# A change to a kernel

A Trainium2 kernel in Tile for eight cores. Each change is traced through the code before it is run; then its result is given, and at the end why.

## The inputs

From the reference program:

~~~python
kernel_name = 'mk_seq_postln_d2_jaxref_r8_36e66a'
~~~

The reference program's inputs, by name, type and shape, before any split over the cores:

~~~text
L0_attn_x: bfloat16 [4, 512, 512]
L0_attn_Wqkv: bfloat16 [512, 384]
L0_attn_bqkv: bfloat16 [384]
L0_attn_Wo: bfloat16 [128, 512]
L0_attn_bo: bfloat16 [512]
L0_ffn_gate_w: bfloat16 [2048, 512]
L0_ffn_gate_scale: bfloat16 [2048, 1]
L0_ffn_up_w: bfloat16 [2048, 512]
L0_ffn_up_scale: bfloat16 [2048, 1]
L0_ffn_down_w: bfloat16 [512, 2048]
L0_ffn_down_scale: bfloat16 [512, 1]
L1_attn_Wqkv: bfloat16 [512, 384]
L1_attn_bqkv: bfloat16 [384]
L1_attn_Wo: bfloat16 [128, 512]
L1_attn_bo: bfloat16 [512]
L1_ffn_w1: bfloat16 [1376, 512]
L1_ffn_w2: bfloat16 [1376, 512]
L1_ffn_w3: bfloat16 [512, 1376]
~~~

## The kernel

This version passes the check below.

~~~python
import math
import concourse.bass as bass
from concourse import mybir
from concourse.libnrt import PhysicalAddress, get_dma_mask_from_physical, logical_to_physical_core_id
from concourse.masks import make_identity
A = mybir.AluOpType
AF = mybir.ActivationFunctionType
AX = mybir.AxisListType
BF = mybir.dt.bfloat16
F32 = mybir.dt.float32
I16 = mybir.dt.int16
I32 = mybir.dt.int32
EIGHT = ("core_a", "core_b", "hbm")
NF4 = [-1.0, -0.6961928009986877, -0.5250730514526367, -0.39491748809814453, -0.28444138169288635,
       -0.18477343022823334, -0.09105003625154495, 0.0, 0.07958029955625534, 0.16093020141124725,
       0.24611230194568634, 0.33791524171829224, 0.44070982933044434, 0.5626170039176941,
       0.7229568362236023, 1.0]
BOUNDS = [(a + b) * 0.5 for a, b in zip(NF4[:-1], NF4[1:])]
NSCALE = 32766.0
def _bf(v):
    import numpy as np
    u = np.array([v], np.float32).view(np.uint32).astype(np.uint64)
    u = ((u + 0x7FFF + ((u >> 16) & 1)) >> 16) << 16
    return float(u.astype(np.uint32).view(np.float32)[0])
def _chain(codes):
    steps, acc = [], 0.0
    for c in codes:
        d = _bf(_bf(c) - acc)
        steps.append(d)
        acc = _bf(acc + d)
    return steps
def input_shard_spec():
    return {
        "L0_attn_x": (("core_a", "core_b"), None, None),
        "L0_ffn_gate_w": (EIGHT, None),
        "L0_ffn_gate_scale": (EIGHT, None),
        "L0_ffn_up_w": (EIGHT, None),
        "L0_ffn_up_scale": (EIGHT, None),
        "L0_ffn_down_w": (None, EIGHT),
        "L1_ffn_w1": (None, EIGHT),
        "L1_ffn_w2": (None, EIGHT),
        "L1_ffn_w3": (EIGHT, None),
    }
def kernel(tc, ins, outs):
    nc = tc.nc
    E = mybir.EngineType
    with tc.sbuf_pool(name="cst", bufs=1) as cp, tc.sbuf_pool(name="wk", bufs=2) as wk, tc.sbuf_pool(name="hp", bufs=1) as hp, \
            tc.psum_pool(name="ps", bufs=2) as ps, \
            tc.manual_schedule(engines={E.PE, E.Activation, E.DVE, E.Pool, E.SP}):
        _body(tc, nc, ins, outs, cp, wk, hp, ps)
def _body(tc, nc, ins, outs, cp, wk, hp, ps):
    V, S, P, T = nc.vector, nc.scalar, nc.gpsimd, nc.tensor
    out = outs[0][:, :, :].rearrange("b s d -> (b s) d")
    G = [list(range(8))]
    SC = 1.0 / math.sqrt(128.0)
    def ct(shape, dt, name):
        return cp.tile(shape, dt, name=name)
    def bank(tag, dt=F32):
        return ps.tile([128, 512] if dt == F32 else [128, 1024], dt, name=tag, tag=tag)
    xa = ct([128, 4, 512], BF, "xa")
    x_d = ins["L0_attn_x"][0, :, :].rearrange("(h p j) c -> p h (j c)", h=2, p=128, j=2)
    xv = xa[:].rearrange("p (h j) c -> p h (j c)", h=2)
    gud = ct([128, 3, 1024], BF, "gud")
    gw = gud[:, 0, :].rearrange("p (a b) -> p a b", a=2)
    uw = gud[:, 1, :].rearrange("p (a b) -> p a b", a=2)
    dw = gud[:, 2, :].rearrange("p (a b) -> p a b", a=4)
    wqkv = [ct([128, 4, 384], BF, f"wqkv{l}") for l in range(2)]
    wo = [ct([128, 512], BF, f"wo{l}") for l in range(2)]
    bqkv = [ct([128, 3], BF, f"bqkv{l}") for l in range(2)]
    bob = [ct([128, 512], BF, f"bob{l}") for l in range(2)]
    gsc = ct([128, 3, 4], BF, "gsc")
    nf = ct([128, 33, 64], BF, "nf")
    part = ct([128, 4], F32, "part")
    pall = [ct([128, 8, 2], F32, f"pall{h}") for h in range(2)]
    wz = ct([128, 128], BF, "wz")
    V.memset(wz[:], 0.0)
    def warm(n, tag="o"):
        pt = bank(tag)
        for _ in range(n):
            T.matmul(pt[:], lhsT=wz[:], rhs=wz[:].unsqueeze(1).to_broadcast([128, 4, 128]), start=True, stop=True)
    zero = ct([128, 1], F32, "zero")
    junk = ct([128, 1], BF, "junk")
    guT = [ct([128, 2, 4, 128], BF, f"guT{j}") for j in range(2)]
    guA = [ct([128, 8, 2, 4, 128], BF, f"guA{j}") for j in range(2)]
    dT = ct([128, 2, 512], BF, "dT")
    dA = ct([128, 8, 2, 512], BF, "dA")
    w12A = ct([128, 8, 1376], BF, "w12A")
    w3A = ct([128, 8, 11, 64], BF, "w3A")
    kv = ct([128, 512], BF, "kv")
    kvr = ct([128, 512], BF, "kvr")
    yo = [ct([128, 512], BF, f"yo{i}") for i in range(2)]
    g0 = guA[0][:].rearrange("p r m c h -> p (r m c h)")
    yA = [g0[:, 4096 * i:4096 * (i + 1)].rearrange("p (r d) -> p r d", r=8) for i in range(2)]
    shared = [*pall, guA[0], guA[1], dA, w12A, w3A, kvr]
    with tc.collective(replica_groups=G, shared_outs=[t[:] for t in shared], sems=13) as cc:
        P.memset(nf[:, 10:11, :], 0.0)
        P.memset(nf[:, 21:22, :], 0.0)
        P.memset(nf[:, 32:33, :], 0.0)
        P.memset(gsc[:, 0:2, 2:4], 0.0)
        w3T = ct([128, 11, 64], BF, "w3T")
        P.memset(w3T[96:128, 10, :], 0.0)
        mhalf = ct([128, 1], F32, "mhalf")
        P.memset(mhalf[:], -0.5)
        ident = ct([128, 128], BF, "ident")
        make_identity(nc, ident[:])
        ones = ct([128, 128], F32, "ones")
        P.memset(ones[:], 1.0)
        V.memset(zero[:], 0.0)
        V.memset(part[:, 3:4], 0.0)
        bqf = [ct([128, 3], F32, f"bqf{l}") for l in range(2)]
        sp = ct([128, 3, 4], F32, "sp")
        sn = ct([128, 3, 4], F32, "sn")
        def load_wqkv(l):
            nc.sync.dma_start(out=wqkv[l][:], in_=ins[f"L{l}_attn_Wqkv"][:, :].rearrange("(k p) f -> p k f", p=128))
        def load_wo(l):
            nc.sync.dma_start(out=wo[l][:], in_=ins[f"L{l}_attn_Wo"][:, :])
            nc.sync.dma_start(out=bob[l][:], in_=ins[f"L{l}_attn_bo"][:].unsqueeze(0).to_broadcast([128, 512]))
        def load_b(l, eng):
            with nc.allow_non_contiguous_dma(reason="small bias"):
                eng.dma_start(out=bqkv[l][:], in_=ins[f"L{l}_attn_bqkv"][:].rearrange("(k p) -> p k", p=128))
        nc.sync.dma_start(out=gw[:], in_=ins["L0_ffn_gate_w"][:, :].rearrange("(j p) d -> p j d", p=128))
        nc.sync.dma_start(out=uw[:], in_=ins["L0_ffn_up_w"][:, :].rearrange("(j p) d -> p j d", p=128))
        sp_pid = nc.sync.partition_id()
        half = sp_pid % 2
        nc.sync.dma_start(out=xv[:, 0:1, :], in_=x_d[:, bass.ds(half, 1), :])
        nc.sync.dma_start(out=xv[:, 1:2, :], in_=x_d[:, bass.ds(1 - half, 1), :])
        load_wqkv(0)
        nc.sync.dma_start(out=dw[:], in_=ins["L0_ffn_down_w"][:, :].rearrange("(b p) h -> p b h", p=128))
        with nc.allow_non_contiguous_dma(reason="small scales"):
            S.dma_start(out=gsc[:, 0, 0:2], in_=ins["L0_ffn_gate_scale"][:, :].rearrange("(j p) o -> p (j o)", p=128))
            S.dma_start(out=gsc[:, 1, 0:2], in_=ins["L0_ffn_up_scale"][:, :].rearrange("(j p) o -> p (j o)", p=128))
            S.dma_start(out=gsc[:, 2, 0:4], in_=ins["L0_ffn_down_scale"][:, :].rearrange("(j p) o -> p (j o)", p=128))
        load_b(0, S)
        load_wo(0)
        for w, key in ((0, "L1_ffn_w1"), (1, "L1_ffn_w2")):
            src = ins[key][:, :]
            nc.sync.dma_start(out=nf[:, 11 * w:11 * w + 10, :], in_=src[0:1280, :].rearrange("(t p) d -> p t d", t=10))
            nc.sync.dma_start(out=nf[0:96, 11 * w + 10, :], in_=src[1280:1376, :])
        w3f = ins["L1_ffn_w3"][:, :].rearrange("(pr two) h -> pr (two h)", two=2)
        for g in range(4):
            n = min(704, 2752 - 704 * g)
            nc.sync.dma_start(out=nf[32 * g:32 * g + 32, 22:33, :].rearrange("p a b -> p (a b)")[:, 0:n],
                              in_=w3f[:, 704 * g:704 * g + n])
        load_b(1, nc.sync)
        load_wqkv(1)
        load_wo(1)
        def evac_bias(dst, src, bias, eng):
            if eng == "s":
                S.activation(out=dst, in_=src, func=AF.Identity, bias=bias)
            else:
                V.tensor_scalar(out=dst, in0=src, scalar1=bias, scalar2=None, op0=A.add)
        def copy(dst, src, eng):
            if eng == "s":
                S.activation(out=dst, in_=src, func=AF.Copy)
            else:
                V.tensor_copy(dst, src)
        sems = list(cc.sems)
        def bcast(dst, src, rep, sizes=None):
            s = sems.pop(0)
            inc = cc.remote_dma_broadcast_einops(dst, src, remote_sem=s, repeat=rep, sizes=sizes)
            cc.wait_inc(s, inc, acquire=[dst])
        def peer(arm, rank):
            phys = logical_to_physical_core_id(arm.logical - arm.logical % 8 + rank, arm.node_id_4)
            return PhysicalAddress.from_phys(phys, node_id=arm.node_id_4), get_dma_mask_from_physical(arm.pa.phys, phys)
        def pair_swap(dst, src):
            s = sems.pop(0)
            for arm in tc.SwitchCoreId([mybir.EngineType.Pool]):
                pa, mask = peer(arm, arm.logical % 8 ^ 1)
                cc.remote_dma(dst, src, remote_sem=s, pid=pa.pnc, routing_id=pa.rid, dma_engine_mask=mask)
                cc.wait_inc(s, mask.bit_count(), acquire=[dst])
        def gather(dst, src):
            halves = [(range(1, 4), sems.pop(0)), (range(4, 8), sems.pop(0))]
            for arm in tc.SwitchCoreId([mybir.EngineType.Pool]):
                me = arm.logical % 8
                for ranks, s in halves:
                    if me in ranks:
                        pa, mask = peer(arm, 0)
                        cc.remote_dma(dst[:, me, :], src, remote_sem=s, pid=pa.pnc, routing_id=pa.rid, dma_engine_mask=mask)
                    if not me:
                        n = sum(peer(arm, r)[1].bit_count() for r in ranks)
                        cc.wait_inc(s, n, acquire=[dst[:, ranks[0]:ranks[-1] + 1, :]])
        am = ct([128, 33], F32, "am")
        rv = ct([128, 33], F32, "rv")
        actq = []
        def fillA(n):
            for _ in range(n):
                if actq:
                    actq.pop(0)()
        def absmax(c):
            s = slice(11 * c, 11 * c + 11)
            V.tensor_reduce(out=am[:, s], in_=nf[:, s, :], axis=AX.X, op=A.max, apply_absolute_value=True)
            V.tensor_scalar(out=rv[:, s], in0=am[:, s], scalar1=1e-30, scalar2=1.0 / NSCALE, op0=A.max, op1=A.mult)
            V.reciprocal(rv[:, s], rv[:, s])
        nis, done = {}, [0, 0, 0]
        def scale_in(c):
            nis[c] = wk.tile([128, 704], I16, name="ni")
            def one(t):
                S.activation(out=nis[c][:, t * 64:(t + 1) * 64], in_=nf[:, 11 * c + t, :], func=AF.Copy, scale=rv[:, 11 * c + t:11 * c + t + 1])
                done[c] += 1
            actq.extend([lambda t=t: one(t) for t in range(11)])
        NEG = list(zip(range(6, -1, -1), _chain(NF4[6::-1])))
        POS = list(zip(range(7, 15), _chain(NF4[8:])))
        halfsum = {}
        def nf4():
            nacc = pacc = None
            while done[0] < 11:
                fillA(1)
            for k in range(8):
                if k == 4:
                    absmax(2)
                    yield 1000
                if k < 7:
                    i, d = NEG[k]
                    t = wk.tile([128, 704], BF, name="nt", bufs=5)
                    V.tensor_scalar(out=t[:], in0=nis[0][:], scalar1=BOUNDS[i] * NSCALE, scalar2=d, op0=A.is_le, op1=A.mult)
                    if nacc is None:
                        nacc = t
                    else:
                        a2 = wk.tile([128, 704], BF, name="na")
                        P.tensor_tensor(out=a2[:], in0=nacc[:], in1=t[:], op=A.add)
                        nacc = a2
                    yield 255
                i, d = POS[k]
                t = wk.tile([128, 704], BF, name="pa") if pacc is None else wk.tile([128, 704], BF, name="pt", bufs=1)
                V.tensor_scalar(out=t[:], in0=nis[0][:], scalar1=BOUNDS[i] * NSCALE, scalar2=d, op0=A.is_gt, op1=A.mult)
                if pacc is None:
                    pacc = t
                    yield 255
                else:
                    a2 = wk.tile([128, 704], BF, name="pa")
                    V.tensor_tensor(out=a2[:], in0=pacc[:], in1=t[:], op=A.add)
                    pacc = a2
                    yield 750
            halfsum["sum"] = sm = wk.tile([128, 704], BF, name="nsum", bufs=1)
            P.tensor_tensor(out=sm[:], in0=pacc[:], in1=nacc[:], op=A.add)
        def nf4_join():
            sm = halfsum["sum"]
            def one(t):
                S.activation(out=wq[0][:, t, :], in_=sm[:, t * 64:(t + 1) * 64], func=AF.Copy, scale=am[:, t:t + 1])
            actq.extend([lambda t=t: one(t) for t in range(11)])
        masks = {1: [], 2: []}
        steps = [(i, d, A.is_le) for i, d in zip(range(6, -1, -1), _chain(NF4[6::-1]))]
        steps += [(i, d, A.is_gt) for i, d in zip(range(7, 15), _chain(NF4[8:]))]
        total = {1: 6, 2: 6}
        accs = {}
        slots = []
        def dead():
            xTf, xaf, wqf = (a[:].rearrange("p a b -> p (a b)") for a in (xT, xa, wqkv[0]))
            gf = gud[:].rearrange("p a b -> p (a b)")
            slots.extend(gf[:, 704 * k:704 * (k + 1)] for k in range(4))
            slots.extend(a[:, 704 * k:704 * (k + 1)] for a in (xTf, xaf, wqf) for k in range(2))
        def mask_steps(c, pairs, quads):
            while done[c] < 11:
                fillA(1)
            first, pairsum = None, []
            for n, (i, d, op) in enumerate(steps):
                while not slots:
                    yield 1 << 30
                t = slots.pop(0)
                V.tensor_scalar(out=t, in0=nis[c][:], scalar1=BOUNDS[i] * NSCALE, scalar2=d, op0=op, op1=A.mult)
                yield 255
                if n >= 2 * pairs:
                    masks[c].append(t)
                elif first is None:
                    first = t
                else:
                    V.tensor_tensor(out=first, in0=first, in1=t, op=A.add)
                    pairsum.append(first)
                    if len(pairsum) == 2 and quads:
                        a, b = pairsum
                        P.tensor_tensor(out=a, in0=a, in1=b, op=A.add)
                        slots.append(b)
                        masks[c].append(a)
                        pairsum.clear()
                        quads -= 1
                    elif not quads:
                        masks[c].append(pairsum.pop())
                    slots.append(t)
                    first = None
                    yield 435
        def accumulate(c, n):
            for _ in range(n):
                if c not in accs:
                    accs[c] = [bank("u"), bank("g"), 0] if c == 1 else [bank("o"), bank("tp"), 0]
                acc = accs[c]
                k = acc[2]
                acc[2] += 1
                while not masks[c]:
                    fill(1)
                t = masks[c].pop(0)
                T.matmul(acc[0][:], lhsT=ident[:], rhs=t[:, 0:512], start=k == 0, stop=k == total[c] - 1)
                T.matmul(acc[1][:, 0:192], lhsT=ident[:], rhs=t[:, 512:704], start=k == 0, stop=k == total[c] - 1)
                slots.append(t)
        def scaled(c, h):
            a, b = ((0, 8), (8, 11))[h]
            V.tensor_tensor(out=wq[c][:, a:b, :], in0=blocks(accs[c][h][:, 0:(b - a) * 64]),
                            in1=am[:, 11 * c + a:11 * c + b].unsqueeze(2).to_broadcast([128, b - a, 64]), op=A.mult)
        wq = [ct([128, 11, 64], BF, f"wq{c}") for c in range(3)]
        w3q = wq[2]
        wT = {}
        def finish12(c, t0, n, tag):
            if t0 == 0:
                wT[c] = wk.tile([64, 1376], BF, name="wT")
            pt = bank(tag, BF)
            cols = 0
            for t in range(t0, t0 + n):
                r = 128 if t < 10 else 96
                T.transpose(pt[0:64, cols:cols + r], wq[c][0:r, t, :], ident[0:r, 0:r])
                cols += r
            S.activation(out=wT[c][:, t0 * 128:t0 * 128 + cols], in_=pt[0:64, 0:cols], func=AF.Copy)
        def trans12(c, tag="tp"):
            finish12(c, 0, 8, tag)
            finish12(c, 8, 3, tag)
        def send12(c):
            bcast(w12A[:, 4 * c:4 * c + 4, :], wT[c][:], "R (i q) f -> S (R q) i f", {"i": 4, "q": 16})
        def finish3():
            pts = [bank("tp") for _ in range(2)]
            ptv = [p[:].rearrange("p (t two pr) -> p t two pr", pr=32, two=2) for p in pts]
            w3qf = w3q[:].rearrange("p a b -> p (a b)")
            for g, f0, n, odd, h0 in ((0, 0, 704, 0, 0), (1, 0, 672, 0, 704), (1, 672, 32, 1, 0), (2, 0, 704, 1, 32), (3, 0, 640, 1, 736)):
                s = slice(32 * g, 32 * g + 32)
                f, h = f0, h0
                while f < f0 + n:
                    p = h % 128
                    m = min({0: 128, 32: 32, 64: 64, 96: 32}[p], f0 + n - f)
                    T.matmul(ptv[h // 1024][p:p + m, h // 128 % 8, odd, :], lhsT=w3qf[:, f:f + m], rhs=ident[:, s], start=True, stop=True)
                    f, h = f + m, h + m
            w3v = w3T[:].rearrange("p t (pr two) -> p t two pr", two=2)
            S.activation(out=w3v[:, 0:8, 0, :], in_=ptv[0][:, :, 0, :], func=AF.Copy)
            S.activation(out=w3v[:, 0:8, 1, :], in_=ptv[0][:, :, 1, :], func=AF.Copy)
            S.activation(out=w3v[:, 8:10, :, :], in_=ptv[1][:, 0:2, :, :], func=AF.Copy)
            S.activation(out=w3v[0:96, 10, :, :], in_=ptv[1][0:96, 2, :, :], func=AF.Copy)
            bcast(w3A[:].rearrange("p r t o -> p r (t o)"), w3T[:].rearrange("p t o -> p (t o)"), "R p f -> S p R f")
        def nf4_all():
            yield from nf4()
            dead()
            yield from mask_steps(1, 7, 2)
            yield from mask_steps(2, 7, 2)
        gen = nf4_all()
        def fill(budget):
            while budget > 0:
                c = next(gen, None)
                if c is None:
                    return
                budget -= c
        def blocks(t):
            return t.rearrange("p (a b) -> p a b", b=64)
        def flat(t):
            return t.rearrange("p a b -> p (a b)")
        scr = hp.tile([128, 1024], BF, name="da")
        S.activation(out=scr[:], in_=flat(gw[:]), func=AF.Abs, accum_out=part[:, 0:1])
        V.tensor_reduce(out=part[:, 1:2], in_=flat(uw[:]), axis=AX.X, op=A.add, apply_absolute_value=True)
        bcast(pall[0][:], part[:, 0:2], "R p k -> S p R k")
        V.tensor_copy(sp[:], gsc[:])
        V.tensor_scalar(out=sn[:], in0=gsc[:], scalar1=-1.0, scalar2=None, op0=A.mult)
        V.tensor_copy(bqf[0][:], bqkv[0][:])
        xT = ct([128, 4, 512], BF, "xT")
        warm(10)
        pts = [bank("tp", BF) for _ in range(2)]
        for h in range(2):
            for c in range(4):
                for k in range(2 * h, 2 * h + 2):
                    T.transpose(pts[c // 2][:, (c % 2) * 512 + k * 128: (c % 2) * 512 + (k + 1) * 128], xa[:, k, c * 128:(c + 1) * 128], ident[:])
            if h == 0:
                warm(3)
        for c in range(4):
            copy(xT[:, c, :], pts[c // 2][:, (c % 2) * 512:(c % 2 + 1) * 512], "vs"[c % 2])
        KT = ct([128, 512], BF, "KT0")
        QT = [ct([128, 256], BF, f"QT{l}") for l in range(2)]
        V0 = ct([128, 4, 128], BF, "V0")
        qp, kp = bank("u"), bank("g")
        for c in range(4):
            T.matmul(kp[:], lhsT=wqkv[0][:, c, 128:256], rhs=xT[:, c, :], start=c == 0, stop=c == 3)
            T.matmul(qp[:, 0:256], lhsT=wqkv[0][:, c, 0:128], rhs=xT[:, c, 0:256], start=c == 0, stop=c == 3)
        red = ct([128, 4], F32, "red")
        thr = ct([128, 2, 3], F32, "thr")
        k7 = 0.7 / (2048.0 * 512.0)
        def threshold_sum(h, n):
            V.tensor_reduce(out=red[:, 2 * h:2 * h + 2], in_=pall[h][:].rearrange("p r k -> p k r"), axis=AX.X, op=A.add)
            tp = bank("o")
            T.matmul(tp[:, 0:n], lhsT=ones[:], rhs=red[:, 2 * h:2 * h + n], start=True, stop=True)
            return tp
        def threshold_scale(tp, h, n):
            V.tensor_scalar(out=thr[:, 0, 2 * h:2 * h + n], in0=tp[:, 0:n], scalar1=k7, scalar2=None, op0=A.mult)
            V.tensor_scalar(out=thr[:, 1, 2 * h:2 * h + n], in0=tp[:, 0:n], scalar1=-k7, scalar2=None, op0=A.mult)
        threshold_scale(threshold_sum(0, 2), 0, 2)
        def ternary(dst_p, dst_n, src, m, col):
            V.tensor_scalar(out=dst_p, in0=src, scalar1=thr[:, 0, m:m + 1], scalar2=sp[:, m, col:col + 1], op0=A.is_gt, op1=A.mult)
            V.tensor_scalar(out=dst_n, in0=src, scalar1=thr[:, 1, m:m + 1], scalar2=sn[:, m, col:col + 1], op0=A.is_lt, op1=A.mult)
        tern = {}
        def gu_tern(j, m):
            a = wk.tile([128, 512], BF, name="ta")
            b = wk.tile([128, 512], BF, name="tb")
            ternary(a[:], b[:], (gw, uw)[m][:, j, :], m, j)
            tern[j, m] = a, b
        def gu_trans(j, m, eng="s"):
            a, b = tern[j, m]
            pt = bank("tp")
            for c in range(4):
                T.matmul(pt[:, c * 128:(c + 1) * 128], lhsT=a[:, c * 128:(c + 1) * 128], rhs=ident[:], start=True, stop=False)
                T.matmul(pt[:, c * 128:(c + 1) * 128], lhsT=b[:, c * 128:(c + 1) * 128], rhs=ident[:], start=False, stop=True)
            copy(guT[j][:, m, :, :].rearrange("p a b -> p (a b)"), pt[:], eng)
        def gu_send(j):
            bcast(guA[j][:].rearrange("p r m c h -> p r (m c h)"), guT[j][:].rearrange("p m c h -> p (m c h)"),
                  "R p f -> S p R f")
        da = hp.tile([128, 4, 256], BF, name="da")
        db = hp.tile([128, 4, 256], BF, name="db")
        def d_tern(b4):
            ternary(da[:, b4, :], db[:, b4, :], dw[:, b4, :], 2, b4)
        def d_trans():
            for j in range(2):
                pt = bank("tp")
                for b4 in range(4):
                    T.matmul(pt[:, b4 * 128:(b4 + 1) * 128], lhsT=da[:, b4, j * 128:(j + 1) * 128], rhs=ident[:], start=True, stop=False)
                    T.matmul(pt[:, b4 * 128:(b4 + 1) * 128], lhsT=db[:, b4, j * 128:(j + 1) * 128], rhs=ident[:], start=False, stop=True)
                S.activation(out=dT[:, j, :], in_=pt[:], func=AF.Copy)
            bcast(dA[:].rearrange("p r j o -> p r (j o)"), dT[:].rearrange("p j o -> p (j o)"), "R p f -> S p R f")
        def bias_row(l, tag):
            bp = bank(tag)
            T.matmul(bp[:], lhsT=bqkv[l][:, 2:3].to_broadcast([128, 128]), rhs=wo[l][:], start=True, stop=False)
            T.matmul(bp[:], lhsT=ident[:], rhs=bob[l][:], start=False, stop=True)
            b = ct([128, 512], F32, f"bo{l}")
            S.activation(out=b[:], in_=bp[:], func=AF.Copy)
            return b
        def score_mm(l, i, keys):
            sc = bank("o")
            n = 512 // len(keys)
            for h, kh in enumerate(keys):
                T.matmul(sc[:, h * n:(h + 1) * n], lhsT=QT[l][:, i * 128:(i + 1) * 128], rhs=kh, start=True, stop=True)
            return sc
        def softmax(sc, i):
            nm = wk.tile([128, 1], F32, name=f"nm{i}")
            mx = wk.tile([128, 1], F32, name=f"mx{i}")
            V.tensor_reduce(out=mx[:], in_=sc[:], axis=AX.X, op=A.max)
            V.tensor_scalar(out=nm[:], in0=mx[:], scalar1=-SC, scalar2=None, op0=A.mult)
            pr = hp.tile([128, 512], BF, name=f"pr{i}")
            sm = wk.tile([128, 1], F32, name=f"sm{i}")
            S.activation(out=pr[:], in_=sc[:], func=AF.Exp, bias=nm[:], scale=SC, accum_out=sm[:])
            return pr, sm
        def probsT(pr, i, eng):
            pt = bank("tp", BF)
            for k in range(4):
                T.transpose(pt[:, k * 128:(k + 1) * 128], pr[:, k * 128:(k + 1) * 128], ident[:])
            pT = hp.tile([128, 4, 128], BF, name=f"pT{i}")
            copy(pT[:].rearrange("p a b -> p (a b)"), pt[:, 0:512], eng)
            return pT
        def pv(i, pT, vals, eng):
            op = bank("u")
            for k in range(4):
                T.matmul(op[:, 0:128], lhsT=vals(k), rhs=pT[:, k, :], start=k == 0, stop=k == 3)
            oT = wk.tile([128, 128], BF, name=f"oT{i}")
            copy(oT[:], op[:, 0:128], eng)
            return oT
        def proj_o(l, oT):
            wp = bank("g")
            T.matmul(wp[:], lhsT=oT[:], rhs=wo[l][:], start=True, stop=True)
            return wp
        def pv_wo(l, i, pT, vals, eng):
            return proj_o(l, pv(i, pT, vals, eng))
        def residual(wp, sm, xb, i):
            ri = wk.tile([128, 1], F32, name=f"ri{i}")
            V.reciprocal(ri[:], sm[:])
            y = hp.tile([128, 512], F32, name=f"y{i}")
            V.scalar_tensor_tensor(out=y[:], in0=wp[:], scalar=ri[:], in1=xb[:, i, :], op0=A.mult, op1=A.add)
            return y
        def layernorm(y, dst, i, view=lambda a: a, mid=lambda: None):
            st = wk.tile([128, 6], F32, name=f"st{i}")
            V.bn_stats(out=st[:], in_=y[:])
            mv = wk.tile([128, 2], F32, name=f"mv{i}")
            V.bn_aggr(out=mv[:], in_=st[:])
            ve = wk.tile([128, 1], F32, name=f"ve{i}")
            V.tensor_scalar(out=ve[:], in0=mv[:, 1:2], scalar1=1e-5, scalar2=None, op0=A.add)
            rs = wk.tile([128, 1], F32, name=f"rs{i}")
            P.tensor_tensor(out=rs[:], in0=ve[:], in1=mhalf[:], op=A.pow)
            mid()
            V.tensor_scalar(out=dst, in0=view(y[:]), scalar1=mv[:, 0:1], scalar2=rs[:], op0=A.subtract, op1=A.mult)
        def transposed(src, dst, i, eng):
            pt = bank("tp", BF)
            for c in range(4):
                T.transpose(pt[:, c * 128:(c + 1) * 128], src[:, c * 128:(c + 1) * 128], ident[:])
            copy(dst[:, :, i * 128:(i + 1) * 128], pt[:, 0:512].rearrange("p (a b) -> p a b", a=4), eng)
        def gate(tiles, gl, xTt, n0=0, nt=256):
            gp = bank("g")
            mm_tiles(gp, tiles, gl, xTt, n0, nt)
            rows, N = tiles[0][1], len(tiles) * nt
            sg = wk.tile([128, 512], BF, name="sg")
            S.activation(out=sg[0:rows, 0:N], in_=gp[0:rows, 0:N], func=AF.Silu)
            return sg
        def mm_tiles(dst, tiles, wl, xTt, n0, nt):
            rows = tiles[0][1]
            for n, (t, _) in enumerate(tiles):
                for c in range(4):
                    T.matmul(dst[0:rows, n * nt:(n + 1) * nt], lhsT=wl(t, c, rows), rhs=xTt[:, c, n0:n0 + nt],
                             start=c == 0, stop=c == 3)
        def up(sg, tiles, ul, xTt, hid, n0=0, nt=256):
            pt = bank("u")
            mm_tiles(pt, tiles, ul, xTt, n0, nt)
            (t, rows), N = tiles[0], len(tiles) * nt
            V.tensor_tensor(out=hid[0:rows, t:t + len(tiles), n0:n0 + nt], in0=pt[0:rows, 0:N].rearrange("p (a b) -> p a b", b=nt),
                            in1=sg[0:rows, 0:N].rearrange("p (a b) -> p a b", b=nt), op=A.mult)
        evac_bias(QT[0][:], qp[:, 0:256], bqf[0][:, 0:1], "v")
        evac_bias(KT[:], kp[:], bqf[0][:, 1:2], "s")
        bo0 = bias_row(0, "u")
        for m in range(2):
            gu_tern(0, m)
        xb = hp.tile([128, 2, 512], F32, name="xb", tag="xb")
        for i in range(2):
            P.tensor_tensor(out=xb[:, i, :], in0=xa[:, i, :], in1=bo0[:], op=A.add)
        sc0 = score_mm(0, 0, [KT[:]])
        sc1 = score_mm(0, 1, [KT[:]])
        gu_trans(0, 0)
        pr0, sm0 = softmax(sc0, 0)
        gu_trans(0, 1, "v")
        gu_send(0)
        vp = bank("g")
        for k in range(4):
            for c in range(4):
                T.matmul(vp[:, k * 128:(k + 1) * 128], lhsT=xT[:, c, k * 128:(k + 1) * 128],
                         rhs=wqkv[0][:, c, 256:384], start=c == 0, stop=c == 3)
        S.activation(out=V0[:].rearrange("p a b -> p (a b)"), in_=vp[:], func=AF.Copy)
        pr1, sm1 = softmax(sc1, 1)
        pT0 = probsT(pr0, 0, "v")
        op0 = pv(0, pT0, lambda k: V0[:, k, :], "v")
        pT1 = probsT(pr1, 1, "s")
        wp0 = proj_o(0, op0)
        scr2 = hp.tile([128, 1024], BF, name="db")
        S.activation(out=scr2[:], in_=flat(dw[:]), func=AF.Abs, accum_out=part[:, 2:3])
        wp1 = pv_wo(0, 1, pT1, lambda k: V0[:, k, :], "s")
        S.activation(out=junk[:], in_=zero[:], func=AF.Silu)
        bcast(pall[1][:], part[:, 2:4], "R p k -> S p R k")
        x1 = ct([128, 2, 512], BF, "x1")
        x1T = hp.tile([128, 4, 256], BF, name="x1T", tag="xTt")
        y0 = residual(wp0, sm0, xb, 0)
        layernorm(y0, x1[:, 0, :], 0, mid=lambda: gu_tern(1, 0))
        warm(6)
        gu_trans(1, 0)
        transposed(x1[:, 0, :], x1T, 0, "s")
        dps = {}
        def residual_mm(i, src):
            dps[i] = bank("o")
            T.matmul(dps[i][:], lhsT=ident[:], rhs=src, start=True, stop=False)
        tp = threshold_sum(1, 1)
        y1 = residual(wp1, sm1, xb, 1)
        residual_mm(0, x1[:, 0, :])
        def mid1():
            threshold_scale(tp, 1, 1)
            gu_tern(1, 1)
        layernorm(y1, x1[:, 1, :], 1, mid=mid1)
        absmax(0)
        scale_in(0)
        hid = hp.tile([128, 16, 256], BF, name="hid", tag="hid")
        budgets = [0, 0, 1500, 1500, 1500, 1500, 1500, 1500]
        def gu0(j, i, after=(lambda: None,) * 2):
            for t, f in zip((8 * j, 8 * j + 4), after):
                tl = [(t + k, 128) for k in range(4)]
                sg = gate(tl, lambda t, c, r: guA[t // 8][:, t % 8, 0, c, :], x1T, i * 128, 128)
                up(sg, tl, lambda t, c, r: guA[t // 8][:, t % 8, 1, c, :], x1T, hid, i * 128, 128)
                f()
                fill(budgets.pop(0))
                fillA(5)
        def gu1_trans():
            gu_trans(1, 1)
            gu_send(1)
            transposed(x1[:, 1, :], x1T, 1, "s")
            residual_mm(1, x1[:, 1, :])
            for b4 in range(3):
                d_tern(b4)
        def d_rest():
            d_tern(3)
            absmax(1)
            scale_in(1)
        gu0(0, 0, (gu1_trans, d_rest))
        gu0(0, 1)
        d_trans()
        gu0(1, 0)
        bo1 = bias_row(1, "tp")
        gu0(1, 1)
        V.tensor_copy(bqf[1][:], bqkv[1][:])
        x2 = ct([128, 2, 512], BF, "x2")
        x2T = hp.tile([128, 4, 256], BF, name="x2T", tag="xTt")
        kvb = {}
        def down0(i):
            dp = dps[i]
            for t in range(16):
                T.matmul(dp[:], lhsT=hid[:, t, i * 128:(i + 1) * 128], rhs=dA[:, t % 8, t // 8, :], start=False, stop=t == 15)
            return dp
        def ln2(dp, i):
            layernorm(dp, x2[:, i, :], i, mid=lambda: fill(750 if not i else 500))
        def kv_proj(i, eng):
            s = slice(i * 128, (i + 1) * 128)
            kp = bank("g")
            for c in range(4):
                T.matmul(kp[:, 0:128], lhsT=wqkv[1][:, c, 128:256], rhs=x2T[:, c, s], start=c == 0, stop=c == 3)
            evac_bias(kv[:, s], kp[:, 0:128], bqf[1][:, 1:2], "s")
            vp = bank("u")
            for c in range(4):
                T.matmul(vp[:, 0:128], lhsT=x2T[:, c, s], rhs=wqkv[1][:, c, 256:384], start=c == 0, stop=c == 3)
            copy(kv[:, 256 + i * 128:384 + i * 128], vp[:, 0:128], eng)
        def q_proj(i):
            s = slice(i * 128, (i + 1) * 128)
            qp = bank("g")
            for c in range(4):
                T.matmul(qp[:, 0:128], lhsT=wqkv[1][:, c, 0:128], rhs=x2T[:, c, s], start=c == 0, stop=c == 3)
            evac_bias(QT[1][:, s], qp[:, 0:128], bqf[1][:, 0:1], "s")
        S.activation(out=junk[:], in_=zero[:], func=AF.Exp)
        dp0 = down0(0)
        nf4_join()
        scale_in(2)
        fillA(len(actq))
        ln2(dp0, 0)
        dp1 = down0(1)
        transposed(x2[:, 0, :], x2T, 0, "s")
        trans12(0)
        kv_proj(0, "s")
        q_proj(0)
        fillA(len(actq))
        xb1 = hp.tile([128, 2, 512], F32, name="xb1", tag="xb")
        P.tensor_tensor(out=xb1[:, 0, :], in0=x2[:, 0, :], in1=bo1[:], op=A.add)
        fill(1000)
        accumulate(1, 2)
        ln2(dp1, 1)
        fill(500)
        transposed(x2[:, 1, :], x2T, 1, "v")
        accumulate(1, 2)
        fill(500)
        kv_proj(1, "v")
        pair_swap(kvr[:], kv[:])
        q_proj(1)
        accumulate(1, 2)
        send12(0)
        P.tensor_tensor(out=xb1[:, 1, :], in0=x2[:, 1, :], in1=bo1[:], op=A.add)
        fill(700)
        keys = [kv[:, 0:256], kvr[:, 0:256]]
        vals = lambda k: (kv, kvr)[k // 2][:, 256 + (k % 2) * 128:384 + (k % 2) * 128]
        pr0, sm0 = softmax(score_mm(1, 0, keys), 0)
        pr1, sm1 = softmax(score_mm(1, 1, keys), 1)
        scaled(1, 0)
        scaled(1, 1)
        warm(6, "g")
        pT0 = probsT(pr0, 0, "v")
        pT1 = probsT(pr1, 1, "s")
        fill(600)
        op0 = pv(0, pT0, vals, "v")
        fill(255)
        op1 = pv(1, pT1, vals, "v")
        wp0 = proj_o(1, op0)
        wp1 = proj_o(1, op1)
        trans12(1, "u")
        S.activation(out=junk[:], in_=zero[:], func=AF.Silu)
        x3 = ct([128, 2, 4, 8, 16], BF, "x3")
        x3T = hp.tile([128, 4, 256], BF, name="x3T", tag="xTt")
        p3 = lambda a: a.rearrange("p (R j q) -> p R j q", R=8, j=4)
        hid1 = hp.tile([128, 11, 256], BF, name="hid1", tag="hid")
        y0 = residual(wp0, sm0, xb1, 0)
        layernorm(y0, x3[:, 0].rearrange("p j R q -> p R j q"), 0, p3, mid=lambda: fill(500))
        send12(1)
        transposed(x3[:, 0].rearrange("p j R q -> p (j R q)"), x3T, 0, "s")
        residual_mm(0, x3[:, 0].rearrange("p j R q -> p R j q"))
        y1 = residual(wp1, sm1, xb1, 1)
        layernorm(y1, x3[:, 1].rearrange("p j R q -> p R j q"), 1, p3, mid=lambda: fill(500))
        fill(9000)
        def gu1(i, mids):
            g1 = lambda tl: (gate(tl, lambda t, c, r: w12A[:, c, t * 128:t * 128 + r], x3T, i * 128, 128), tl)
            u1 = lambda sg, tl: up(sg, tl, lambda t, c, r: w12A[:, 4 + c, t * 128:t * 128 + r], x3T, hid1, i * 128, 128)
            a = g1([(t, 128) for t in range(0, 4)])
            mids.pop(0)()
            b = g1([(t, 128) for t in range(4, 8)])
            mids.pop(0)()
            u1(*a)
            mids.pop(0)()
            u1(*b)
            mids.pop(0)()
            u1(*g1([(8, 128), (9, 128)]))
            u1(*g1([(10, 96)]))
        outv = out.rearrange("(r p j) d -> p r j d", r=8, p=128, j=2)
        def down1(i):
            dp = dps[i]
            for t in range(11):
                r = 128 if t < 10 else 96
                T.matmul(dp[:], lhsT=hid1[0:r, t, i * 128:(i + 1) * 128], rhs=w3A[0:r, :, t, :], start=False, stop=t == 10)
            layernorm(dp, yo[i][:], i)
            gather(yA[i], yo[i][:])
            with tc.If(sp_pid == 0):
                nc.sync.dma_start(out=outv[:, 0, i, :], in_=yo[i][:])
                nc.sync.dma_start(out=outv[:, 1:4, i, :], in_=yA[i][:, 1:4, :])
                nc.sync.dma_start(out=outv[:, 4:8, i, :], in_=yA[i][:, 4:8, :])
        def acc3():
            accumulate(2, 6)
            scaled(2, 0)
            scaled(2, 1)
        def x3T1():
            transposed(x3[:, 1].rearrange("p j R q -> p (j R q)"), x3T, 1, "s")
            residual_mm(1, x3[:, 1].rearrange("p j R q -> p R j q"))
        idle = lambda: None
        gu1(0, [idle, acc3, x3T1, finish3])
        gu1(1, [idle] * 4)
        down1(0)
        down1(1)
~~~

## The check

Each version is built for the chip and then run in the instruction-level simulator with its race detector on. The run must end, and the outputs must be finite and agree with the reference within bounds. A version can fail by a data race, a semaphore race, a deadlock, NaN or inf, wrong values, a read of memory that it has not written, or a refusal by the build. The simulator fills memory that was never written with NaN and refuses most reads of bytes that still belong to an earlier tile. Tile gives a tile its slot at its first write; tiles of one tag take their slots in the order in which the code first writes them, while other ready work may be reordered; a deadlock over slots is found when the kernel is built. The race detector takes semaphore waits and drains, with what follows from them, as order. Queue order serves between TensorE's matmuls and transposes, except in the row-tile case below; on another engine it does not order a compute instruction's write after an earlier compute instruction's read, whatever the distance. It also counts as data races, when nothing orders them, two engines on one PSUM bank and 32-partition quadrant, reads included; two matmuls from different row tiles of one tiling mode into one bank and quadrant; and two Pool instructions in which different Q7 cores both read or both write the same 16 partitions, the cores being counted from each operand's start partition. A wait on an engine's compute instruction covers its earlier compute instructions. Most reads of SBUF or PSUM bytes last written under another tensor's name are refused, padding included.

## Change 1, to the kernel above

~~~diff
--- before.py
+++ after.py
@@ -463,16 +463,23 @@
             y = hp.tile([128, 512], F32, name=f"y{i}")
             V.scalar_tensor_tensor(out=y[:], in0=wp[:], scalar=ri[:], in1=xb[:, i, :], op0=A.mult, op1=A.add)
             return y
-        def layernorm(y, dst, i, view=lambda a: a, mid=lambda: None):
+        eps = ct([128, 1], F32, "eps")
+        V.memset(eps[:], 1e-5)
+        def layernorm(y, dst, i, view=lambda a: a, mid=lambda: None, on_act=False):
             st = wk.tile([128, 6], F32, name=f"st{i}")
             V.bn_stats(out=st[:], in_=y[:])
             mv = wk.tile([128, 2], F32, name=f"mv{i}")
             V.bn_aggr(out=mv[:], in_=st[:])
-            ve = wk.tile([128, 1], F32, name=f"ve{i}")
-            V.tensor_scalar(out=ve[:], in0=mv[:, 1:2], scalar1=1e-5, scalar2=None, op0=A.add)
             rs = wk.tile([128, 1], F32, name=f"rs{i}")
-            P.tensor_tensor(out=rs[:], in0=ve[:], in1=mhalf[:], op=A.pow)
+            if on_act:
+                S.activation(out=rs[:], in_=mv[:, 1:2], func=AF.Sqrt, bias=eps[:])
+            else:
+                ve = wk.tile([128, 1], F32, name=f"ve{i}")
+                V.tensor_scalar(out=ve[:], in0=mv[:, 1:2], scalar1=1e-5, scalar2=None, op0=A.add)
+                P.tensor_tensor(out=rs[:], in0=ve[:], in1=mhalf[:], op=A.pow)
             mid()
+            if on_act:
+                V.reciprocal(rs[:], rs[:])
             V.tensor_scalar(out=dst, in0=view(y[:]), scalar1=mv[:, 0:1], scalar2=rs[:], op0=A.subtract, op1=A.mult)
         def transposed(src, dst, i, eng):
             pt = bank("tp", BF)
@@ -532,7 +539,8 @@
         x1T = hp.tile([128, 4, 256], BF, name="x1T", tag="xTt")
         y0 = residual(wp0, sm0, xb, 0)
         layernorm(y0, x1[:, 0, :], 0, mid=lambda: gu_tern(1, 0))
-        warm(6)
+        bo1 = bias_row(1, "tp")
+        warm(5)
         gu_trans(1, 0)
         transposed(x1[:, 0, :], x1T, 0, "s")
         dps = {}
@@ -573,7 +581,6 @@
         gu0(0, 1)
         d_trans()
         gu0(1, 0)
-        bo1 = bias_row(1, "tp")
         gu0(1, 1)
         V.tensor_copy(bqf[1][:], bqkv[1][:])
         x2 = ct([128, 2, 512], BF, "x2")
@@ -585,7 +592,7 @@
                 T.matmul(dp[:], lhsT=hid[:, t, i * 128:(i + 1) * 128], rhs=dA[:, t % 8, t // 8, :], start=False, stop=t == 15)
             return dp
         def ln2(dp, i):
-            layernorm(dp, x2[:, i, :], i, mid=lambda: fill(750 if not i else 500))
+            layernorm(dp, x2[:, i, :], i, mid=lambda: fill(500 if not i else 255), on_act=True)
         def kv_proj(i, eng):
             s = slice(i * 128, (i + 1) * 128)
             kp = bank("g")
@@ -602,7 +609,7 @@
             for c in range(4):
                 T.matmul(qp[:, 0:128], lhsT=wqkv[1][:, c, 0:128], rhs=x2T[:, c, s], start=c == 0, stop=c == 3)
             evac_bias(QT[1][:, s], qp[:, 0:128], bqf[1][:, 0:1], "s")
-        S.activation(out=junk[:], in_=zero[:], func=AF.Exp)
+        S.activation(out=junk[:], in_=zero[:], func=AF.Sqrt)
         dp0 = down0(0)
         nf4_join()
         scale_in(2)
@@ -619,6 +626,7 @@
         fill(1000)
         accumulate(1, 2)
         ln2(dp1, 1)
+        S.activation(out=junk[:], in_=zero[:], func=AF.Exp)
         fill(500)
         transposed(x2[:, 1, :], x2T, 1, "v")
         accumulate(1, 2)
@@ -646,6 +654,7 @@
         wp0 = proj_o(1, op0)
         wp1 = proj_o(1, op1)
         trans12(1, "u")
+        warm(6)
         S.activation(out=junk[:], in_=zero[:], func=AF.Silu)
         x3 = ct([128, 2, 4, 8, 16], BF, "x3")
         x3T = hp.tile([128, 4, 256], BF, name="x3T", tag="xTt")
@@ -678,7 +687,7 @@
             for t in range(11):
                 r = 128 if t < 10 else 96
                 T.matmul(dp[:], lhsT=hid1[0:r, t, i * 128:(i + 1) * 128], rhs=w3A[0:r, :, t, :], start=False, stop=t == 10)
-            layernorm(dp, yo[i][:], i)
+            layernorm(dp, yo[i][:], i, on_act=True)
             gather(yA[i], yo[i][:])
             with tc.If(sp_pid == 0):
                 nc.sync.dma_start(out=outv[:, 0, i, :], in_=yo[i][:])
@@ -690,9 +699,11 @@
             scaled(2, 1)
         def x3T1():
             transposed(x3[:, 1].rearrange("p j R q -> p (j R q)"), x3T, 1, "s")
-            residual_mm(1, x3[:, 1].rearrange("p j R q -> p R j q"))
         idle = lambda: None
-        gu1(0, [idle, acc3, x3T1, finish3])
+        gu1(0, [idle, idle, x3T1, acc3])
+        finish3()
+        residual_mm(1, x3[:, 1].rearrange("p j R q -> p R j q"))
         gu1(1, [idle] * 4)
+        S.activation(out=junk[:], in_=zero[:], func=AF.Sqrt)
         down1(0)
         down1(1)
~~~

### Trace

1. Hunks in order.
   - `layernorm`: new tile `eps` [128,1] F32, memset by V. With `on_act`, S writes `rs` as Sqrt(var + eps) and V inverts it in place after `mid()`. `ve` and the Pool `pow` remain on the other path.
   - `bo1 = bias_row(1, "tp")` moves from between the last two `gu0` calls to just after the first layer-norm. `warm(6)` becomes `warm(5)`, tag "o".
   - `ln2`: fill budgets drop to 500/255, and it uses `on_act`.
   - Junk activations: Sqrt before `down0(0)`, Exp after `ln2(dp1, 1)`, Sqrt before `down1(0)`.
   - A new `warm(6)`, tag "o", after `trans12(1, "u")`.
   - `down1` uses `on_act`.
   - In `gu1(0)` the mids become idle, idle, x3T1, acc3. `finish3` and `residual_mm(1)` follow it.

2. New operands. `S.activation(out=rs[:], in_=mv[:, 1:2], func=AF.Sqrt, bias=eps[:])` reads fp32 SBUF with a [128,1] pointer bias, a form that the Trainium skill's ScalarE page allows (func(scale·in + bias)). `eps` is written under its own name by `V.memset(eps[:], 1e-5)` before any call. Variance plus 1e-5 is positive, so the root is nonzero and the reciprocal finite. The same page flags Rsqrt as inaccurate and advises a reciprocal beside Sqrt; that is the pairing used. Its measured Sqrt error is tens of ULP, far below bf16 rounding.

3. Is `rs` ordered? S writes it; V reads and overwrites it in `V.reciprocal(rs[:], rs[:])`; V then reads it as `scalar2`. All three go through one Tile tile with ordinary accesses, so Tile records S→V and V→V read-after-write and emits the semaphores. `mid()` only emits mask or NF4 work on other tiles. `rs{i}` has two buffers, and its earlier uses on Pool and V end long before. In `ln2`, `y` is a PSUM bank that V alone reads after the matmuls stop, so ACT never touches that bank here. Closed.

4. Early `bo1`. It reads `bqkv[1]`, `wo[1]` and `bob[1]`. All three DMAs are emitted in the prologue (`load_b(1, nc.sync)`, `load_wo(1)`) into fresh single-buffer tiles, and no prologue DMA on that queue waits for PE. PE may stall on them, but no cycle forms. For "tp", the earlier users are the `probsT` banks, evacuated by copies emitted before. The bias bank itself is evacuated by the `S.activation` inside `bias_row`, ahead of `gu_trans(1, 0)`. `bo1` is first read at `xb1`, much later.

5. PSUM tag "o", layer 0. From sc0 on, first writes go sc0, sc1, warm, threshold tp, dps[0], dps[1]. tp is freed by `threshold_scale` in `mid1`, before `residual_mm(1, ...)`. The count matches the old order, with one fewer warm matmul.

6. PSUM tag "o", layer 1, two slots. The order is now sc0, sc1, warm, dps[0], acc2, dps[1]. Both score banks are read by softmax instructions emitted before warm, so warm obtains a slot. warm has no reader and frees itself after its matmuls. dps[0] is then held until `down1(0)`. acc2 takes the other slot and is freed by `scaled(2, 0)`. Would dps[1] need dps[0]'s slot? With strict rotation it would, but slots come from a free pool, and the old order dps[0], acc2, dps[1] made the same demand. `residual_mm(1, ...)` is emitted after `acc3`, so acc2's slot is the free one. No deadlock.

7. "tp" in the reordered tail. `x3T1` writes one bank and S copies it out. `acc3` then takes a "tp" bank for columns 512..703, read by `scaled(2, 1)`. `finish3` needs two banks at once. Their predecessors are the x3T1 bank (copied) and acc2's (read by scaled), all emitted earlier, so two become free. `w3q` is `wq[2]`, fully written by both `scaled` calls (blocks 0..7 and 8..10) before `finish3`. "g" and "u" hold only `gate`/`up` tiles, consumed in the same order as before.

8. Readiness of x3T. `gu1(0)` reads columns 0:128, written by the earlier `transposed(..., 0, "s")`. `x3T1` writes 128:256 before `gu1(1)`. dps[1] starts with start=True after `finish3` and ends in `down1(1)`, so its accumulation group is whole.

9. Fill budgets. A smaller fill delays generator steps. `accumulate` contains `while not masks[c]: fill(1)`, so missing masks are produced on demand. Can slots run out there? Ten views exist. Chunk 1 leaves 2 quads + 3 pairs + 1 single = 6 masks, matching `total[1] = 6`; its temporaries fit in the other four, and its three `accumulate(1, 2)` calls return all six. Chunk 2 then has ten for six masks. `nf4_join` needs `halfsum["sum"]` from the gu0 budgets, which are unchanged (six of 1500 against about 8290). `scale_in(2)` still precedes any step of chunk 2, so `fillA` terminates.

10. Cross-core order. Semaphores are popped in the same sequence: part0, gu0, part1, gu1, d, swap, two sends, w3, four for the gathers, thirteen in all. Does a gather into core 0's `guA[0]` still follow core 0's reads? A remote core waits for core 0's `send12` and w3 broadcasts, whose transposes come after the gu0 matmuls in PE order. Later `finish3` keeps that chain. Removing `pow` from Pool removes no needed wait: gather waits for `yo[i]`, written by V.

11. Junk activations write `junk` from `zero`; sqrt(0) = 0 and nothing reads it. Added space is one small padded tile against a sum near 199,000 bytes plus small tiles, with over 10 KiB left.

12. Nothing found breaks. The riskiest new item is the extra "o" tile with dps[1] after `acc3`; the emission of `scaled(2, 0)` before `residual_mm(1, ...)` closes it. The forecast is that the version passes.

Verdict before the run: it passes the check (chance of passing: 90 in 100).

### Result

The version passed the check.

## Why change 1 passed

A near version deadlocked:

~~~text
concourse.bass_interp.DeadlockException: Deadlock detected!
Tile o_2322 (needed by I-2324, InstMatmult from kernel.py::291) is waiting for a slot of tag 'o' (without tag= or offset=, a tile's tag is its name) of pool 'ps' (bufs=2); all of that tag's slots are held by o_2211, o_2302.
If the tiles on a line above must be live at the same time, raise bufs= for their tag or give some of them another tag.
Core 0, ins I-2325, InstMatmult from kernel.py::292 deadlocked waiting for instruction I-2324, InstMatmult from kernel.py::291 to start in instruction I-2325
[cut]
~~~

From that version to this one:

~~~diff
--- before.py
+++ after.py
@@ -479,6 +479,7 @@
                 P.tensor_tensor(out=rs[:], in0=ve[:], in1=mhalf[:], op=A.pow)
             mid()
-            V.tensor_scalar(out=dst, in0=view(y[:]), scalar1=mv[:, 0:1], scalar2=rs[:], op0=A.subtract,
-                            op1=A.divide if on_act else A.mult)
+            if on_act:
+                V.reciprocal(rs[:], rs[:])
+            V.tensor_scalar(out=dst, in0=view(y[:]), scalar1=mv[:, 0:1], scalar2=rs[:], op0=A.subtract, op1=A.mult)
         def transposed(src, dst, i, eng):
             pt = bank("tp", BF)
@@ -699,8 +700,8 @@
         def x3T1():
             transposed(x3[:, 1].rearrange("p j R q -> p (j R q)"), x3T, 1, "s")
-            residual_mm(1, x3[:, 1].rearrange("p j R q -> p R j q"))
         idle = lambda: None
         gu1(0, [idle, idle, x3T1, acc3])
         finish3()
+        residual_mm(1, x3[:, 1].rearrange("p j R q -> p R j q"))
         gu1(1, [idle] * 4)
         S.activation(out=junk[:], in_=zero[:], func=AF.Sqrt)
~~~

The tightest place is PSUM tag `o`, which has two slots. After `residual_mm(0, ...)`, `dps[0]` holds one slot until `layernorm` in `down1(0)` has read it. `acc3` needs the other slot, because `accumulate(2, 6)` takes `[bank("o"), bank("tp"), 0]`, and `scaled(2, 0)` frees it.

This version writes `dps[1]` only after that: `residual_mm(1, ...)` stands after `finish3()`, so it takes the slot that `scaled(2, 0)` released.

In the near version `residual_mm(1, ...)` stood inside `x3T1`, while the mids were already `[idle, idle, x3T1, acc3]`. `dps[1]` therefore took the second slot before `acc3`, and neither bank could be released before `down1`. Its message fits: `o_2322` waits while `o_2211` and `o_2302` hold both slots. Counted back from the hunk header at `layernorm`, lines 291 and 292 are the two matmuls of `accumulate`, so these are I-2324 and I-2325. `o_2322` is then `accs[2][0]`, since only chunk 2 takes `bank("o")` there, and the two holders are `dps[0]` and `dps[1]`. The other hunk, `A.divide` against a reciprocal, takes no bank of tag `o`.

The deciding rule comes from the code's `bufs=2`, the message and the check: tiles live together need a slot each, and, as the check states, tiles of one tag are first written in code order. The kernel before the change was protected by `[idle, acc3, x3T1, finish3]`, where `acc3` ran before `x3T1`. The near version failed while building, so nothing of it reached a chip.

The trace in hindsight. The forecast was right. Step 6 decided it: it lists sc0, sc1, `warm`, `dps[0]`, acc2, `dps[1]` and places acc2's release at `scaled(2, 0)`, ahead of `residual_mm(1, ...)`.

Recounted: the yields of `nf4` are 1000 + 7·255 + 255 + 7·750 = 8290 against 9000 budgeted. The views in `dead` are 4 + 2 + 2 + 2 = 10, each chunk leaves 2 + 3 + 1 = 6 masks, and 13 semaphores are popped. The larger SBUF tiles come to about 199,000 bytes.



The result settles for the build and the simulator the doubts on early `bo1`, the extra `warm(6)`, the smaller fills and the in-place reciprocal; on a chip they are not run.

To carry over. When a change reorders helpers that take PSUM banks of one tag, list that tag's first writes in code order with the last read that frees each bank, and check that an accumulator held open to a later stage does not take the last slot before a shorter-lived user.
